# A change to a kernel

A Trainium2 kernel in raw Bass. Each change is traced through the code before it is run; then its result is given, and at the end why.

## The inputs

The reference program's inputs, by name, type and shape:

~~~text
x: float32 [8, 112, 256]
ctx_1024: float32 [8, 375, 256]
mask_Bx1xS2_ik0: int32 [8, 1, 375]
L0_attn_in_proj_w: float32 [1024, 256]
L0_attn_conv_w: float32 [512, 1, 4]
L0_attn_conv_b: float32 [512]
L0_attn_x_proj_w: float32 [96, 512]
L0_attn_dt_head_w: float32 [512, 64]
L0_attn_dt_head_b: float32 [512]
L0_attn_out_proj_w: float32 [256, 512]
L0_attn_D: float32 [512]
L0_xattn_Wq: float32 [256, 256]
L0_xattn_bq: float32 [256]
L0_xattn_Wk: float32 [256, 256]
L0_xattn_bk: float32 [256]
L0_xattn_Wv: float32 [256, 256]
L0_xattn_bv: float32 [256]
L0_xattn_Wo: float32 [256, 256]
L0_xattn_bo: float32 [256]
L0_ffn_gate_w: float32 [8, 256]
L0_ffn_shared_gate: float32 [512, 256]
L0_ffn_shared_up: float32 [512, 256]
L0_ffn_shared_down: float32 [256, 512]
L0_ffn_r_gate: float32 [8, 512, 256]
L0_ffn_r_up: float32 [8, 512, 256]
L0_ffn_r_down: float32 [8, 256, 512]
~~~

## The kernel

This version passes the check below. Parts that the changes do not touch are left out, as marked.

~~~python
import numpy as np
import concourse.bass as bass
from concourse import mybir
from contextlib import ExitStack
B, L, DM = 8, 112, 256
DI, N, R, W = 512, 16, 64, 4
S2 = 375
H, DK = 16, 16
F, E = 512, 8
P = 128
C = DI // P
MC = DM // P
T = B * L
HT = T // 2
HL = L // 2
# ... lines 16 to 21 stand in the diff
ARENA = 21500
TURN = 8
LEAD = 2
# ... lines 25 to 28 left out
I32 = mybir.dt.int32
ALU = mybir.AluOpType
ACT = mybir.ActivationFunctionType
AX = mybir.AxisListType
def spread(ap, axis, n):
    a = ap.unsqueeze(axis)
    shape = list(a.shape)
    shape[axis] = n
    return a.broadcast_to(shape)
def decoder_kernel(nc, io, out):
    with ExitStack() as ctx:
        def sb(name, shape, dt=F32):
            return ctx.enter_context(nc.sbuf_tensor(name, shape, dt))
        def sem(name):
            return ctx.enter_context(nc.semaphore(name))
        bank = [ctx.enter_context(nc.psum_tensor(f"bank{i}", [P, 512], F32)) for i in range(8)]
        ident = sb("ident", [P, P])
        neg_ident = sb("neg_ident", [P, P])
        ones = sb("ones", [P, P])
# ... lines 48 to 58 left out
        step_gain = sb("step_gain", [P, L])
        conv_w = sb("conv_w", [P, C, W])
        vecs = sb("vecs", [P, 3, C])
# ... lines 62 to 72 stand in the diff
        def field(n):
            at_rec[0] += n
            return slice(at_rec[0] - n, at_rec[0])
        MASKS = N
# ... lines 77 to 83 stand in the diff
        ks_all = arena[:, 0:L * BN].rearrange("p (t n) -> p t n", t=L)
        m_g = sb("m_g", [P, C, N + 1, B])
        m_b = sb("m_b", [P, C, P])
        s_b = sb("s_b", [P, C, P])
        outer = sb("outer", [P, C, BN])
# ... lines 89 to 109 left out
        at = [0]
        def take(n):
            at[0] += n
            assert at[0] <= ARENA, at[0]
            return arena[:, at[0] - n:at[0]]
# ... lines 115 to 123 left out
        k_sq = take(L * B).rearrange("p (t b) -> p t b", b=B)
        ks_t = take(P)[0:L, :]
        kd_row = y_a[:, 0:LP].rearrange("p t c b -> p (t c b)")[:, 0:L * N].rearrange("p (t n) -> p t n", n=N)
        sp_a = x_in.rearrange("p c t b -> p (c t b)")[:, 0:HL * C * B]
        sp_e = x_in.rearrange("p c t b -> p (c t b)")[:, HL * C * B:2 * HL * C * B]
# ... lines 129 to 140 stand in the diff
        at[0] = 0
        y_g = take(C * T).rearrange("p (c b t) -> p c b t", c=C, b=B)
        prob_t = [y_g.rearrange("p c b t -> p (c b t)")[:, i * KC * 4 * L:(i + 1) * KC * 4 * L]
# ... lines 144 to 151 stand in the diff
        row_max = [take(P) for _ in range(2)]
        o_raw = take(4 * L).rearrange("p (g q) -> p g q", g=4)
        assert at[0] <= L * BN
        rec_flat = rec[:, :, :].rearrange("p t f -> p (t f)")
        k_t = [rec_flat[:, i * 4 * S2:(i + 1) * 4 * S2].rearrange("p (g s) -> p g s", g=4) for i in range(2)]
        v_at, v_n = 2 * 4 * S2, KC * H * 32
        v_t = [rec_flat[:, v_at + i * v_n:v_at + (i + 1) * v_n].rearrange("p (k h e) -> p k h e", k=KC, h=H) for i in range(2)]
        mask_f = rec_flat[:, v_at + 2 * v_n:v_at + 2 * v_n + S2]
        q_s = eps_a[:, :, :, :].rearrange("p t c b -> p (t c b)").rearrange("p (g t) -> p g t", g=4)
        mask_i = [sb(f"mask_i{i}", [P, S2], I32) for i in range(2)]
# ... lines 162 to 185 stand in the diff
        conv_ready, conv_step, x_ready = sem("conv_ready"), sem("conv_step"), sem("x_ready")
        lo_ready, lo_moved = sem("lo_ready"), sem("lo_moved")
        kq_ready, kq_moved = sem("kq_ready"), sem("kq_moved")
        dt_ready, sp_act, sp_dve = sem("dt_ready"), sem("sp_act"), sem("sp_dve")
        tab, row_done, row_moved = sem("tab"), sem("row_done"), sem("row_moved")
        kt_ready, kt_moved, sq_ready, sq_moved = sem("kt_ready"), sem("kt_moved"), sem("sq_ready"), sem("sq_moved")
        base_ready, err_ready, g_ready, y_saved = sem("base_ready"), sem("err_ready"), sem("g_ready"), sem("y_saved")
        e_copied, a_ready, mgm_ready = sem("e_copied"), sem("a_ready"), sem("mgm_ready")
        mg_ready, ur_ready, v_ready = sem("mg_ready"), sem("ur_ready"), sem("v_ready")
        trace1_ready, gram1_ready, spread_ready = sem("trace1_ready"), sem("gram1_ready"), sem("spread_ready")
        trace_ready, gram_ready, bd_ready = sem("trace_ready"), sem("gram_ready"), sem("bd_ready")
# ... lines 197 to 202 left out
        now_ready, ma0_ready = sem("now_ready"), sem("ma0_ready")
        att_in, ctx_in = sem("att_in"), [sem("ctx_in0"), sem("ctx_in1")]
        y_step, yb_half, yb_ready, proj_ready, qb_ready = sem("y_step"), sem("yb_half"), sem("yb_ready"), sem("proj_ready"), sem("qb_ready")
        h1_ready, h2_ready, ln, std_ready, x1_ready = sem("h1_ready"), sem("h2_ready"), sem("ln"), sem("std_ready"), sem("x1_ready")
        x1b_ready, x1t_ready, x1t_moved, x1t_copied = sem("x1b_ready"), sem("x1t_ready"), sem("x1t_moved"), sem("x1t_copied")
        kp_ready, kp_moved, vp_ready, vp_moved = sem("kp_ready"), sem("kp_moved"), sem("vp_ready"), sem("vp_moved")
        qp_ready, q_moved, q_copied, msk = sem("qp_ready"), sem("q_moved"), sem("q_copied"), sem("msk")
        qbd_ready, sc_ready, max_ready, mxt_ready = sem("qbd_ready"), sem("sc_ready"), sem("max_ready"), sem("mxt_ready")
        qa_ready, qmx_ready, st_ready, exp_ready = sem("qa_ready"), sem("qmx_ready"), sem("st_ready"), sem("exp_ready")
        pv_ready, o_copied, ot_ready, inv_ready, att_ready = sem("pv_ready"), sem("o_copied"), sem("ot_ready"), sem("inv_ready"), sem("att_ready")
        cleared = sem("cleared")
# ... lines 214 to 231 stand in the diff
                sp.dma_start(dst[:, :], io[name]).then_inc(const_in, 16)
            sp.dma_start(block_mask[:, :, :], io["c_bmask"]).then_inc(const_in, 16)
            sp.dma_start(pick[:, :], io["c_pick"]).then_inc(const_in, 16)
            sp.dma_start(spread_u[:, :], io["c_spread"]).then_inc(const_in, 16)
            sp.dma_start(tile_mask[:, :], io["c_tile"]).then_inc(const_in, 16)
            sp.dma_start(xt, io["xt"]).then_inc(pre_in, 16)
            sp.dma_start(w_in, io["w_in"]).then_inc(pre_in, 16)
            sp.dma_start(conv_w[:, :, :], io["conv_w"]).then_inc(const_in, 16)
            sp.dma_start(vecs[:, :, :], io["vecs"]).then_inc(const_in, 16)
            sp.dma_start(w_dt_lo, io["w_lo"]).then_inc(const_in, 16)
            sp.dma_start(w_k, io["w_k"]).then_inc(const_in, 16)
            sp.dma_start(w_q, io["w_q"]).then_inc(const_in, 16)
            sp.dma_start(w_dt, io["w_dt"]).then_inc(const_in, 16)
            sp.dma_start(w_out[:, :, :], io["w_out"]).then_inc(const_in, 16)
            sp.dma_start(bias_qk[:, :, :], io["bias_qk"]).then_inc(const_in, 16)
            sp.dma_start(bias_rows[:, :, :], io["bias_rows"]).then_inc(const_in, 16)
            sp.wait_ge(kt_moved, 1)
            sp.dma_start(ks_dram, ks_t).then_inc(k_out, 16)
            sp.wait_ge(k_out, 16)
            sp.wait_ge(sp_dve, 2 * 6)
            sp.wait_ge(row_moved, 4)
            sp.wait_ge(sq_moved, 2)
            for q in range(4):
# ... lines 255 to 272 stand in the diff
            sp.wait_ge(y_out, 16 * B)
        @block.tensor
        def _(pe):
            mm = nc.tensor.matmul
# ... lines 277 to 353 left out
            zeros = m_b[:, :, :].rearrange("p c n -> p (c n)")
# ... lines 355 to 451 left out
            def batch(b, par, loads, first=False, last=False):
                nxt = b + 1
                for g in range(4):
# ... lines 455 to 475 left out
                    if last:
                        pe.wait_ge(qa_ready, LEAD + b * 4 + (g + 1))
                    else:
                        pe.wait_ge(kp_moved, LEAD + nxt * 4 + (g + 1))
                    if g < 3:
                        turn_max(b, g + 1)
# ... lines 482 to 488 stand in the diff
            for k in range(KC):
                v_project(0, 0, k, bank[1 + k])
            pe.wait_ge(yb_ready, 1)
            pe.wait_ge(yb_half, 2)
# ... lines 493 to 499 left out
            def turn_rows(src, ready, done, first_bank):
                for b in range(B):
                    if ready is not None:
                        pe.wait_ge(ready, b + 1)
                    for m in range(MC):
                        last = nc.tensor.transpose(bank[first_bank + 2 * m + b // 4][:, (b % 4) * L:(b % 4 + 1) * L],
                                                   src[0:L, b, m * P:(m + 1) * P], ident[0:L, 0:L])
                    last.then_inc(done, 1)
# ... lines 508 to 537 left out
            turn_rows(x2, x2_ready, x2t_ready, 0)
            pe.wait_ge(x2t_moved, 2)
            pe.wait_ge(x2t_copied, 2)
            for b in range(B):
                for m in range(MC):
# ... lines 543 to 584 stand in the diff
            dve.wait_ge(const_in, 16 * 19)
            v.memset(x_in[:, :, 0:W - 1, :], 0.0).then_inc(zeroed, 1)
            v.memset(x_a[:, L:LP], 0.0).then_inc(zeroed, 1)
            v.memset(kq[:, L:LP, 0:B], 0.0).then_inc(zeroed, 1)
            v.memset(kq[:, 0:2, B:2 * B], 0.0).then_inc(zeroed, 1)
            v.memset(rec[:, L - 1, F_NEXT.start:F_TINY.start], 0.0).then_inc(zeroed, 1)
            v.memset(m_g[:, :, :, :], 0.0).then_inc(zeroed, 1)
            v.memset(m_b[:, :, :], 0.0).then_inc(zeroed, 1)
            v.memset(s_b[:, :, :], 0.0).then_inc(zeroed, 1)
# ... lines 594 to 600 left out
            for c in range(C):
# ... lines 602 to 610 left out
                for w in range(W):
                    win = x_in[:, c, w:w + L, :].rearrange("p t b -> p (t b)")
                    if w == 0:
                        ins = v.tensor_scalar(acc_c, win, conv_w[:, c, 0:1], None, ALU.mult)
                    else:
                        dve.wait_ge(conv_step, c * W + w)
                        ins = v.scalar_tensor_tensor(acc_c, win, conv_w[:, c, w:w + 1], acc_c, ALU.mult, ALU.add)
# ... lines 618 to 754 left out
            def layer_norm(src, src_ready, rows_per, dst, n, done):
                for b in range(B):
                    dve.wait_ge(src_ready, b // rows_per + 1)
                    v.bn_stats(stat[0:L, 6 * b:6 * b + 6], src[0:L, b, :]).then_inc(ln, 1)
                for b in range(B):
                    dve.wait_ge(ln, n * 17 + b + 1)
                    v.bn_aggr(mean_var[:, b, :], stat[0:L, 6 * b:6 * b + 6]).then_inc(ln, 1)
                dve.wait_ge(std_ready, n + 1)
                v.reciprocal(stat[0:L, 160:168], stat[0:L, 64:72]).then_inc(ln, 1)
                dve.wait_ge(ln, n * 17 + 17)
                for b in range(B):
                    v.tensor_scalar(dst[0:L, b, :], src[0:L, b, :], mean_var[:, b, 0:1], stat[0:L, 160 + b:161 + b],
                                    ALU.subtract, ALU.mult).then_inc(done, 1)
# ... lines 768 to 825 left out
            for c in range(C):
                v.scalar_tensor_tensor(y_g[:, c], x_a[:, 0:L, c, :].rearrange("p t b -> p b t"), vecs[:, 2, c:c + 1],
                                       y_a[:, 2:LP, c, :].rearrange("p t b -> p b t"), ALU.mult, ALU.add).then_inc(y_step, 1)
            dve.wait_ge(y_step, C)
            for c in range(2, C):
                ins = v.tensor_tensor(y_g[:, c], y_g[:, c], z_a[:, :, c, :].rearrange("p t b -> p b t"), ALU.mult)
            ins.then_inc(yb_ready, 1)
            v.tensor_scalar(q_bias, bias_qk[:, 0, :], DK ** -0.5, None, ALU.mult).then_inc(qb_ready, 1)
            dve.wait_ge(cleared, 4)
            prepare_mask(0, 0, 1)
            for g in range(4):
# ... lines 837 to 843 stand in the diff
                                xb[0:L, 2 * j:2 * j + 2, :], ALU.add).then_inc(h1_ready, 1)
            layer_norm(h1, h1_ready, 2, x1, 0, x1_ready)
            for hf in range(2):
                dve.wait_ge(x1t_ready, 4 * hf + 4)
                v.tensor_copy(x1t[:, 1, hf * HT:(hf + 1) * HT], bank[6 + hf][:, 0:HT]).then_inc(x1t_moved, 1)
            dve.wait_ge(qb_ready, 1)
            for hf in range(2):
                for g in range(2, 4):
                    dve.wait_ge(qp_ready, 4 * hf + g + 1)
                    v.tensor_scalar(q_s[:, g, hf * HT:(hf + 1) * HT], bank[4 * hf + g][:, 0:HT], DK ** -0.5,
                                    q_bias[:, g:g + 1], ALU.mult, ALU.add).then_inc(q_moved, 1)
# ... lines 855 to 864 left out
            def move_turned(dst, ready, moved):
                for hf in range(2):
                    dve.wait_ge(ready, 4 * hf + 4)
                    v.tensor_copy(dst[:, 1, hf * HT:(hf + 1) * HT], bank[2 + hf][:, 0:HT]).then_inc(moved, 1)
# ... lines 869 to 878 left out
            v.tensor_reduce(top_logit[0:L, :], logits, AX.X, ALU.max).then_inc(top, 1)
            dve.wait_ge(top, 1)
            v.tensor_tensor(lg[0:L], logits, spread(top_logit[0:L, :], 2, E), ALU.is_equal).then_inc(top, 1)
            dve.wait_ge(top, 2)
            v.tensor_tensor(lg[0:L], lg[0:L], spread(tie_rank[0:L, :], 1, B), ALU.mult).then_inc(top, 1)
            dve.wait_ge(top, 3)
# ... lines 885 to 918 stand in the diff
            act.wait_ge(const_in, 16 * 19)
            for c in range(C):
                act.wait_ge(conv_step, (c + 1) * W)
                a(x_a[:, 0:L, c, :], conv[:, c % 2, :].rearrange("p (t b) -> p t b", b=B), ACT.Silu,
                  bias=vecs[:, 0, c:c + 1]).then_inc(x_ready, 1)
            for n in range(2 * C):
                c, hf = n // 2, n % 2
                act.wait_ge(xz_ready, 2 * C + n + 1)
                a(z_a[:, hf * HL:(hf + 1) * HL, c, :], bank[n % 4][:, 0:HT].rearrange("p (t b) -> p t b", b=B),
                  ACT.Silu).then_inc(z_done, 1)
# ... lines 929 to 962 left out
            def move_turned(dst, ready, moved, first_bank):
                for hf in range(2):
                    act.wait_ge(ready, 4 * hf + 4)
                    nc.scalar.copy(dst[:, 0, hf * HT:(hf + 1) * HT], bank[first_bank + hf][:, 0:HT]).then_inc(moved, 1)
# ... lines 967 to 982 left out
            for hf in range(2):
                for g in range(2):
                    act.wait_ge(qp_ready, 4 * hf + g + 1)
                    a(q_s[:, g, hf * HT:(hf + 1) * HT], bank[4 * hf + g][:, 0:HT], ACT.Identity,
                      bias=q_bias[:, g:g + 1], scale=DK ** -0.5).then_inc(q_copied, 1)
            batch(0, first=True)
            with act.Fori(1, B) as b:
                batch(b)
            copy_values(B - 1)
            move_turned(at_t, att_t_ready, att_copied, 0)
            deviation(1)
# ... lines 994 to 1008 stand in the diff
            pool.wait_ge(zeroed, 12)
            pool.wait_ge(ks_in, 64)
            pool.wait_ge(row_moved, 4)
            pool.wait_ge(tab, 8)
            with pool.Fori(0, L // 2) as i:
                for par in range(2):
# ... lines 1015 to 1017 left out
                    nc.gpsimd.tensor_copy(now[par][:, 0:REC], rec[:, bass.ds(t, 1), :].rearrange("p o f -> p (o f)")).then_inc(now_ready, 1)
# ... lines 1019 to 1027 left out
                    nc.gpsimd.tensor_tensor(flat_m, flat_m, outer[:, 1:C, :], ALU.add).then_inc(ma_ready, 1)
# ... lines 1029 to 1031 left out
                nc.gpsimd.memset(v_t[par][:, :, :, DK:], 1.0).then_inc(cleared, 1)
                nc.gpsimd.memset(row_max[par], 0.0).then_inc(cleared, 1)
            for c in range(2):
# ... lines 1035 to 1045 stand in the diff
                nc.gpsimd.tensor_tensor(q_bd[g % 2], spread(q_s[:, g, bass.ds(b * L, L)], 1, 4),
                                        spread(head_rows, 2, L), ALU.mult).then_inc(qbd_ready, 1)
            def q_max_blocks(b, g, fresh=False):
                pool.wait_ge(qa_ready, LEAD + b * 4 + (g + 1))
                if not fresh:
                    pool.wait_ge(st_ready, LEAD + b * 4 * KC + KC * (g - 1))
# ... lines 1052 to 1068 left out
            nc.gpsimd.tensor_tensor(xb[0:L], x1[0:L], spread(bias_rows[0:L, 1, :], 1, B), ALU.add).then_inc(x1b_ready, 1)
            q_max_blocks(0, 0, fresh=True)
            batch(0, first=True)
# ... lines 1072 to 1088 stand in the diff
    small = np.zeros((P, 64), f)
    small[:, 0:8] = (p[:, None] % B == np.arange(B))
    small[:, 8:12] = (p[:, None] // 32 == np.arange(4))
    small[:, 16:32] = (p[:, None] // B == np.arange(N))
    small[:, 32:48] = NS_A * small[:, 16:32]
    mask_row, max_row = p % 32 == DK, p % 32 == DK + 1
    small[:, 48] = np.where(mask_row, NEG, np.where(max_row, 0.0, 1.0))
# ... lines 1096 to 1101 stand in the diff
    row_of = 32 * (np.arange(C * B) // B) + np.arange(C * B) % B
    pick = np.concatenate([p[:, None] == row_of, p[:, None] == row_of + B], 1).astype(f)
    return {
        "c_ident": np.eye(P, dtype=f), "c_neg": -np.eye(P, dtype=f), "c_ones": np.ones((P, P), f),
# ... lines 1106 to 1111 stand in the diff
    return w.reshape(-1, n, w.shape[-1]).transpose(1, 0, 2)
def _pad_heads(w):
# ... lines 1114 to 1119 stand in the diff
    i = {k.replace("L0_", ""): np.asarray(a) for k, a in inputs.items()}
    x = i["x"]
    xp = i["attn_x_proj_w"]
    bq, bk = _pad_heads(i["xattn_bq"]), _pad_heads(i["xattn_bk"])
    bq.reshape(H, 32)[:, DK] = DK ** 0.5
    bk.reshape(H, 32)[:, DK] = 1.0
    bk.reshape(H, 32)[:, DK + 1] = 1.0
    arrays = {
# ... lines 1128 to 1139 left out
        "wq": _chunks(_pad_heads(i["xattn_Wq"]).T),
        "wk": _chunks(_pad_heads(i["xattn_Wk"]).T),
        "wv": _chunks(i["xattn_Wv"].T),
        "wo": _chunks(i["xattn_Wo"].T),
# ... lines 1144 to 1152 stand in the diff
    sent, io = {}, {}
    for name, a in arrays.items():
        a = np.ascontiguousarray(a)
        sent[f"in_{name}"] = a
        io[name] = nc.dram_tensor(f"in_{name}", a.shape, mybir.dt.from_np(a.dtype), kind="ExternalInput").ap()
# ... lines 1158 to 1161 left out
~~~

## The check

Each version is built for the chip and then run in the instruction-level simulator with its race detector on. The run must end, and the outputs must be finite and agree with the reference within bounds. A version can fail by a data race, a semaphore race, a deadlock, NaN or inf, wrong values, a read of memory that it has not written, or a refusal by the build. The simulator fills memory that was never written with NaN and refuses most reads of bytes that still belong to an earlier tile. The race detector takes semaphore waits and drains, with what follows from them, as order. Queue order serves between TensorE's matmuls and transposes, except in the row-tile case below; on another engine it does not order a compute instruction's write after an earlier compute instruction's read, whatever the distance. It also counts as data races, when nothing orders them, two engines on one PSUM bank and 32-partition quadrant, reads included; two matmuls from different row tiles of one tiling mode into one bank and quadrant; and two Pool instructions in which different Q7 cores both read or both write the same 16 partitions, the cores being counted from each operand's start partition. A wait on an engine's compute instruction covers its earlier compute instructions. Most reads of SBUF or PSUM bytes last written under another tensor's name are refused, padding included.

## Change 1, to the kernel above

~~~diff
--- before.py
+++ after.py
@@ -16,6 +16,8 @@
 BN = B * N
 KC = 3
 KW = S2 // KC
+NT = (T + E * (P - 1)) // P
+EW = MC * 2 * F + C * DM
 LP = L + 2
 BETA = 0.9
 NS_A, NS_B, NS_C = 3.4445, -4.775, 2.0315
@@ -62,11 +64,21 @@
         bias_qk = sb("bias_qk", [P, 2, 4])
         bias_rows = sb("bias_rows", [P, 2, DM])
         w_out = sb("w_out", [P, C, DM])
-        x_a = sb("x_a", [P, LP, C, B])
-        z_a = sb("z_a", [P, L, C, B])
-        eps_a = sb("eps_a", [P, L, C, B])
-        y_a = sb("y_a", [P, LP, C, B])
-        kq = sb("kq", [P, LP, 2 * B])
+        tables = sb("tables", [P, E * EW])
+        t_at = [0]
+        def table(t, *dims):
+            n = int(np.prod(dims))
+            t_at[0] += t * n
+            flat = tables[:, t_at[0] - t * n:t_at[0]]
+            if len(dims) == 2:
+                return flat.rearrange("p (t c b) -> p t c b", t=t, c=dims[0])
+            return flat.rearrange("p (t n) -> p t n", t=t)
+        y_a = table(LP, C, B)
+        x_a = table(LP, C, B)
+        z_a = table(L, C, B)
+        kq = table(LP, 2 * B)
+        assert t_at[0] >= E // 2 * EW
+        eps_a = table(L, C, B)
         k_col = sb("k_col", [P, L])
         ks_col = sb("ks_col", [P, L])
         at_rec = [0]
@@ -77,7 +89,8 @@
         F_COL, F_TRACE, F_ROW, F_NEXT = field(1), field(N + 1), field(N), field(N)
         F_AK, F_TINY, F_KQ = field(1), field(1), field(2 * B)
         REC = at_rec[0]
-        rec = sb("rec", [P, L, REC])
+        rec = table(L, REC)
+        assert t_at[0] <= E * EW
         now_all = [sb(f"now{i}", [P, MASKS + REC + 2 * B]) for i in range(2)]
         now = [x[:, MASKS:] for x in now_all]
         arena = sb("arena", [P, ARENA])
@@ -129,12 +142,13 @@
         sp_u = xt.rearrange("p m t -> p (m t)")[:, 0:HL * C * B]
         sp_l = w_in.rearrange("p m t -> p (m t)")[:, 0:HL * C * B]
         at[0] = L * BN
+        wo = take(MC * DM).rearrange("p (m e) -> p m e", m=MC)
+        w_gate = take(MC * E).rearrange("p (m e) -> p m e", m=MC)
+        xb = take(B * DM).rearrange("p (b d) -> p b d", b=B)
+        shared_at = at[0]
         wq = take(MC * 512).rearrange("p (m e) -> p m e", m=MC)
         wk = take(MC * 512).rearrange("p (m e) -> p m e", m=MC)
         wv = take(MC * DM).rearrange("p (m e) -> p m e", m=MC)
-        wo = take(MC * DM).rearrange("p (m e) -> p m e", m=MC)
-        w_gate = take(MC * E).rearrange("p (m e) -> p m e", m=MC)
-        xb = take(B * DM).rearrange("p (b d) -> p b d", b=B)
         ctx_t = [take(MC * S2).rearrange("p (m s) -> p m s", m=MC) for _ in range(2)]
         stat = take(168)
         row_inv = take(H)
@@ -144,8 +158,9 @@
                   .rearrange("p (k q) -> p k q", k=KC) for i in range(2)]
         x1t = take(MC * T).rearrange("p (m t) -> p m t", m=MC)
         x1 = take(B * DM).rearrange("p (b d) -> p b d", b=B)
+        att = take(B * DM).rearrange("p (b d) -> p b d", b=B)
         h1 = take(B * DM).rearrange("p (b d) -> p b d", b=B)
-        att = take(B * DM).rearrange("p (b d) -> p b d", b=B)
+        hid_at = at[0] - B * DM
         q_bd = [take(4 * L).rearrange("p (h q) -> p h q", h=4) for _ in range(2)]
         q_mx = [take(4 * L).rearrange("p (h q) -> p h q", h=4) for _ in range(2)]
         q_aug = [take(L) for _ in range(2)]
@@ -162,24 +177,40 @@
         q_bias = small[:, 60:64]
         x2 = xb
         at_t = x1t
-        x2t = q_s[:, 0:MC, :]
+        x2t = arena[:, 0:MC * T].rearrange("p (m t) -> p m t", m=MC)
         xs = att
         acc = x1
         lg, top_logit, top_rank = stat[:, 96:160].rearrange("p (b e) -> p b e", b=B), stat[:, 80:88], stat[:, 88:96]
         score = stat[:, 72:80]
         onehot = sb("onehot", [P, B, E])
-        xst = rec_flat[:, 0:MC * T].rearrange("p (m t) -> p m t", m=MC)
-        hid = rec_flat[:, MC * T:MC * T + C * T].rearrange("p (c t) -> p c t", c=C)
-        gate = arena[:, 0:2 * HT].rearrange("p (u t) -> p u t", u=2)
-        z_flat = z_a[:, :, :, :].rearrange("p t c b -> p (t c b)")
-        wg = z_flat[:, 0:MC * F].rearrange("p (m f) -> p m f", m=MC)
-        wu = z_flat[:, MC * F:2 * MC * F].rearrange("p (m f) -> p m f", m=MC)
-        wd = y_a[:, 0:2 * C * DM // (C * B)].rearrange("p t c b -> p (t c b)").rearrange("p (s c d) -> p s c d", s=2, c=C)
-        wg2 = x_a[:, 0:32].rearrange("p t c b -> p (t c b)").rearrange("p (m f) -> p m f", m=MC)
-        wu2 = x_a[:, 32:64].rearrange("p t c b -> p (t c b)").rearrange("p (m f) -> p m f", m=MC)
-        wg_s, wu_s = [wg, wg2], [wu, wu2]
-        fin = x_a[:, 64:72].rearrange("p t c b -> p (t c b)")
-        stat3 = x_a[:, 80:82].rearrange("p t c b -> p (t c b)")
+        shared = arena[:, shared_at:shared_at + EW]
+        wg = shared[:, 0:MC * F].rearrange("p (m f) -> p m f", m=MC)
+        wu = shared[:, MC * F:2 * MC * F].rearrange("p (m f) -> p m f", m=MC)
+        wd = shared[:, 2 * MC * F:EW].rearrange("p (c d) -> p c d", c=C)
+        hid = arena[:, hid_at:hid_at + C * T].rearrange("p (c t) -> p c t", c=C)
+        gate = arena[:, MC * T:MC * T + 2 * HT].rearrange("p (u t) -> p u t", u=2)
+        w_r = tables[:, :].rearrange("p (e w f) -> p e w f", e=E, f=F)
+        rows_in = [arena[:, MC * T + 2 * HT + i * DM:MC * T + 2 * HT + (i + 1) * DM] for i in range(2)]
+        x1t_flat = x1t.rearrange("p m t -> p (m t)")
+        rows_t = [x1t_flat[:, i * DM:(i + 1) * DM] for i in range(2)]
+        hid_t = [x1t_flat[:, 2 * DM + i * F:2 * DM + (i + 1) * F] for i in range(2)]
+        silu_r = [m_b[:, :, :].rearrange("p c n -> p (c n)"), s_b[:, :, :].rearrange("p c n -> p (c n)")]
+        hid_r = [outer[:, :, :].rearrange("p c n -> p (c n)"), w_out[:, 0:2, :].rearrange("p c n -> p (c n)")]
+        y_r = [w_out[:, 2, :], w_out[:, 3, :]]
+        route_c = sb("route_c", [P, 112])
+        before_e, tile_start, tile_no, digit = (route_c[:, 0:64], route_c[:, 64:72], route_c[:, 72:72 + NT],
+                                                route_c[:, 96:96 + NT])
+        earlier = sb("earlier", [P, L])
+        route = arena[:, hid_at + C * T:hid_at + C * T + 512]
+        r_tot, r_pre, r_pos = route[:, 0:64], route[:, 64:128], route[:, 128:192]
+        r_cmp, r_tri = route[:, 192:256], route[:, 256:320]
+        r_end_cmp = route[:, 320:320 + NT * E]
+        r_cnt, r_tiles, r_base, r_end, r_slot = (route[:, 432 + 8 * i:440 + 8 * i] for i in range(5))
+        r_tile = route[:, 472:472 + NT]
+        slot_i = sb("slot_i", [P, B], I32)
+        expert_i = sb("expert_i", [P, 2], I32)
+        rows_dram = nc.dram_tensor("rows_dram", [NT * P, DM], F32, kind="Internal").ap()
+        out_dram = nc.dram_tensor("out_dram", [NT * P, DM], F32, kind="Internal").ap()
         const_in, pre_in, k_out, ks_in = sem("const_in"), sem("pre_in"), sem("k_out"), sem("ks_in")
         zeroed = sem("zeroed")
         xz_ready, x_moved, z_done = sem("xz_ready"), sem("x_moved"), sem("z_done")
@@ -214,18 +245,23 @@
         att_t_ready, att_moved, att_copied = sem("att_t_ready"), sem("att_moved"), sem("att_copied")
         wo_ready, x2_ready, x2t_ready, x2t_moved, x2t_copied = sem("wo_ready"), sem("x2_ready"), sem("x2t_ready"), sem("x2t_moved"), sem("x2t_copied")
         lg_ready, top, score_ready, xs_ready = sem("lg_ready"), sem("top"), sem("score_ready"), sem("xs_ready")
-        xst_ready, xst_moved, xst_copied = sem("xst_ready"), sem("xst_moved"), sem("xst_copied")
-        ffn_in = [sem("ffn_in0"), sem("ffn_in1")]
+        shared_in, routed_in, rows_zero, rows_out = sem("shared_in"), sem("routed_in"), sem("rows_zero"), sem("rows_out")
+        count_ready, route_step, route_ready = sem("count_ready"), sem("route_step"), sem("route_ready")
         gate_ready, up_ready, silu_ready, hid_ready = sem("gate_ready"), sem("up_ready"), sem("silu_ready"), sem("hid_ready")
-        down_ready, acc_ready, ln3, std3_ready = sem("down_ready"), sem("acc_ready"), sem("ln3"), sem("std3_ready")
-        y_ready, y_out, fin_free = sem("y_ready"), sem("y_out"), sem("fin_free")
+        down_ready, acc_ready = sem("down_ready"), sem("acc_ready")
+        rows_in_ready = [sem("rows_in0"), sem("rows_in1")]
+        turned, turned_moved, rg_ready, ru_ready = sem("turned"), sem("turned_moved"), sem("rg_ready"), sem("ru_ready")
+        rsilu_ready, rhid_ready, rht_ready, rht_moved = sem("rsilu_ready"), sem("rhid_ready"), sem("rht_ready"), sem("rht_moved")
+        ry_ready, ry_moved, tile_out, back_in = sem("ry_ready"), sem("ry_moved"), [sem("tile_out0"), sem("tile_out1")], sem("back_in")
+        sum_ready, y_ready, y_out = sem("sum_ready"), sem("y_ready"), sem("y_out")
         block = ctx.enter_context(nc.Block())
         @block.sync
         def _(sp):
             for s in (mb_ready, wbd_ready, pbd_ready, sb_ready, y_saved, w_ready, ma0_ready,
                       kp_ready, kp_moved, vp_ready, vp_moved, msk, qbd_ready, sc_ready, max_ready, mxt_ready,
                       qa_ready, qmx_ready, st_ready, exp_ready, pv_ready, o_copied, ot_ready, inv_ready, att_ready,
-                      down_ready, fin_free, hid_ready, acc_ready):
+                      turned, turned_moved, rsilu_ready, rhid_ready, rht_ready, rht_moved, ry_ready, ry_moved,
+                      rg_ready, ru_ready):
                 sp.sem_inc(s, LEAD)
             for dst, name in ((ident, "c_ident"), (neg_ident, "c_neg"), (ones, "c_ones"),
                               (block_ones, "c_block"), (small, "c_small"), (step_gain, "c_gain")):
@@ -255,18 +291,33 @@
                 n = L // 4
                 sp.dma_start(ks_all[:, q * n:(q + 1) * n, :],
                              ks_dram[q * n:(q + 1) * n, :].partition_broadcast(P)).then_inc(ks_in, 16)
+            sp.dma_start(route_c[:, :], io["c_route"]).then_inc(att_in, 16)
+            sp.dma_start(earlier[:, :], io["c_earlier"]).then_inc(att_in, 16)
+            sp.dma_start(rows_dram, io["c_zero"]).then_inc(rows_zero, 16)
             for dst, name in ((wq, "wq"), (wk, "wk"), (wv, "wv"), (wo, "wo"), (w_gate, "w_gate")):
                 sp.dma_start(dst, io[name]).then_inc(att_in, 16)
             sp.dma_start(xb[0:L], io["x"].rearrange("b t d -> t b d")).then_inc(att_in, 16)
             for b in range(2):
                 sp.dma_start(ctx_t[b], io["ctx_t"][b]).then_inc(ctx_in[b], 16)
                 sp.dma_start(mask_i[b][:, :], io["mask"][b].partition_broadcast(P)).then_inc(ctx_in[b], 16)
+            sp.wait_ge(yb_half, 2)
+            sp.wait_ge(yb_ready, 1)
+            for e in range(E // 2):
+                sp.dma_start(tables[:, e * EW:(e + 1) * EW], io["w_r"][e]).then_inc(routed_in, 16)
             for b in range(2, B):
                 sp.wait_ge(kp_ready, LEAD + (b - 1) * 4)
                 sp.wait_ge(vp_ready, LEAD + (b - 1) * KC)
                 sp.wait_ge(msk, LEAD + (b - 1) * 3)
                 sp.dma_start(ctx_t[b % 2], io["ctx_t"][b]).then_inc(ctx_in[b % 2], 16)
                 sp.dma_start(mask_i[b % 2][:, :], io["mask"][b].partition_broadcast(P)).then_inc(ctx_in[b % 2], 16)
+            sp.wait_ge(kp_ready, LEAD + B * 4)
+            sp.wait_ge(vp_ready, LEAD + B * KC)
+            sp.dma_start(shared, io["w_shared"]).then_inc(shared_in, 16)
+            sp.wait_ge(pv_ready, LEAD + B * 4)
+            sp.wait_ge(qa_ready, LEAD + B * 4)
+            sp.wait_ge(qbd_ready, LEAD + B * 4)
+            for e in range(E // 2, E):
+                sp.dma_start(tables[:, e * EW:(e + 1) * EW], io["w_r"][e]).then_inc(routed_in, 16)
             for b in range(B):
                 sp.wait_ge(y_ready, b + 1)
                 sp.dma_start(out[b], h1[0:L, b, :]).then_inc(y_out, 16)
@@ -482,7 +533,7 @@
                     elif not last:
                         turn_max(nxt, 0)
             pe.wait_ge(y_saved, LEAD + LP)
-            pe.wait_ge(att_in, 16 * 6)
+            pe.wait_ge(att_in, 16 * 8)
             pe.wait_ge(ctx_in[0], 32)
             for g in range(4):
                 k_project(0, 0, g, bank[4 + g])
@@ -543,42 +594,84 @@
                     last = mm(bank[4][0:L, b * E:(b + 1) * E], x2t[:, m, b * L:(b + 1) * L], w_gate[:, m, :],
                               start=(m == 0), stop=(m == MC - 1))
             last.then_inc(lg_ready, 1)
-            turn_rows(xs, xs_ready, xst_ready, 0)
-            def expert(n, s, src):
-                for f in range(C):
-                    for hf in range(2):
-                        k = f * 2 + hf
-                        if k < 2:
-                            pe.wait_ge(hid_ready, LEAD + n * 8 + 0)
-                        else:
-                            pe.wait_ge(hid_ready, LEAD + n * 8 + (k - 1))
+            pe.wait_ge(top, 5)
+            one_hot = onehot[0:L].rearrange("p b e -> p (b e)")
+            mm(bank[5][0:L, 0:B * E], earlier[0:L, :], one_hot, start=True, stop=True).then_inc(count_ready, 1)
+            mm(bank[6][:, 0:B * E], ones[0:L, :], one_hot, start=True, stop=True).then_inc(count_ready, 1)
+            pe.wait_ge(shared_in, 16)
+            for f in range(C):
+                for hf in range(2):
+                    k = f * 2 + hf
+                    if k >= 2:
+                        pe.wait_ge(hid_ready, k - 1)
+                    for weights, to, ready in ((wg, bank[k % 2], gate_ready), (wu, bank[2 + k % 2], up_ready)):
                         for m in range(MC):
-                            last = mm(bank[k % 2][:, 0:HT], wg_s[s][:, m, f * P:(f + 1) * P],
-                                      src[:, m, hf * HT:(hf + 1) * HT], start=(m == 0), stop=(m == MC - 1))
-                        last.then_inc(gate_ready, 1)
-                        for m in range(MC):
-                            last = mm(bank[2 + k % 2][:, 0:HT], wu_s[s][:, m, f * P:(f + 1) * P],
-                                      src[:, m, hf * HT:(hf + 1) * HT], start=(m == 0), stop=(m == MC - 1))
-                        last.then_inc(up_ready, 1)
-                pe.wait_ge(hid_ready, LEAD + n * 8 + 8)
-                for b in range(B):
-                    if b < 2:
-                        pe.wait_ge(acc_ready, LEAD + n * 8 + 0)
-                    else:
-                        pe.wait_ge(acc_ready, LEAD + n * 8 + (b - 1))
-                    for c in range(C):
-                        last = mm(bank[4 + b % 2][0:L, 0:DM], hid[:, c, b * L:(b + 1) * L], wd[:, s, c, :],
-                                  start=(c == 0), stop=(c == C - 1))
-                    last.then_inc(down_ready, 1)
-            pe.wait_ge(xst_moved, 2)
-            pe.wait_ge(xst_copied, 2)
-            pe.wait_ge(ffn_in[0], 48)
-            expert(0, 0, x2t)
-            with pe.Fori(0, E // 2) as i:
-                pe.wait_ge(ffn_in[1], (i + 1) * 48)
-                expert(i * 2 + 1, 1, xst)
-                pe.wait_ge(ffn_in[0], (i + 2) * 48)
-                expert(i * 2 + 2, 0, xst)
+                            last = mm(to[:, 0:HT], weights[:, m, f * P:(f + 1) * P],
+                                      x2t[:, m, hf * HT:(hf + 1) * HT], start=(m == 0), stop=(m == MC - 1))
+                        last.then_inc(ready, 1)
+            pe.wait_ge(route_ready, 1)
+            for b in range(B):
+                if b == 0:
+                    pe.wait_ge(hid_ready, 7)
+                if b == B // 2 - 1:
+                    pe.wait_ge(hid_ready, 8)
+                if b >= 2:
+                    pe.wait_ge(acc_ready, b - 1)
+                for c in range(C):
+                    last = mm(bank[4 + b % 2][0:L, 0:DM], hid[:, c, b * L:(b + 1) * L], wd[:, c, :],
+                              start=(c == 0), stop=(c == C - 1))
+                last.then_inc(down_ready, 1)
+            def turn_in(par, j, loads):
+                pe.wait_ge(rows_in_ready[par], 16 * loads)
+                pe.wait_ge(turned_moved, LEAD + j)
+                for m in range(MC):
+                    last = nc.tensor.transpose(bank[7][:, m * P:(m + 1) * P], rows_in[par][:, m * P:(m + 1) * P], ident[:, :])
+                last.then_inc(turned, 1)
+            def gate_up(par, j, turn):
+                pe.wait_ge(turned_moved, LEAD + j + 1)
+                pe.wait_ge(rhid_ready, LEAD + j - 1)
+                e = (experts[par] >> (turn * 3)) & (E - 1)
+                for first_w, to, ready in ((0, bank[par], rg_ready), (MC, bank[2 + par], ru_ready)):
+                    for m in range(MC):
+                        last = mm(to[:, :], rows_t[par][:, m * P:(m + 1) * P],
+                                  w_r[:, bass.ds(e, 1), first_w + m, :].rearrange("p o f -> p (o f)"),
+                                  start=(m == 0), stop=(m == MC - 1))
+                    last.then_inc(ready, 1)
+            def turn_hidden(par, j):
+                pe.wait_ge(rhid_ready, LEAD + j + 1)
+                pe.wait_ge(rht_moved, LEAD + j)
+                for c in range(C):
+                    last = nc.tensor.transpose(bank[4][:, c * P:(c + 1) * P], hid_r[par][:, c * P:(c + 1) * P], ident[:, :])
+                last.then_inc(rht_ready, 1)
+            def down(par, j, turn):
+                pe.wait_ge(rht_moved, LEAD + j + 1)
+                pe.wait_ge(ry_moved, LEAD + j - 1)
+                e = (experts[par] >> (turn * 3)) & (E - 1)
+                for c in range(C):
+                    last = mm(bank[5 + par][:, 0:DM], hid_t[par][:, c * P:(c + 1) * P],
+                              w_r[:, bass.ds(e, 1), 2 * MC + c // 2, (c % 2) * DM:(c % 2 + 1) * DM].rearrange("p o f -> p (o f)"),
+                              start=(c == 0), stop=(c == C - 1))
+                last.then_inc(ry_ready, 1)
+            def tile(par, j, turn, loads):
+                gate_up(par, j, turn)
+                turn_hidden(1 - par, j - 1)
+                turn_in(1 - par, j + 1, loads)
+                down(1 - par, j - 1, turn if par == 1 else turn - 1)
+            pe.wait_ge(acc_ready, B)
+            turn_in(0, 0, 1)
+            pe.wait_ge(routed_in, 16 * E)
+            pe.wait_ge(route_ready, 2)
+            experts = [pe.value_load(expert_i[0:1, u:u + 1], min_val=0, max_val=E ** (NT // 2) - 1) for u in range(2)]
+            gate_up(0, 0, 0)
+            turn_in(1, 1, 1)
+            with pe.Fori(0, NT // 2 - 1) as i:
+                tile(1, i * 2 + 1, i, i + 2)
+                tile(0, i * 2 + 2, i + 1, i + 2)
+            gate_up(1, NT - 1, NT // 2 - 1)
+            turn_hidden(0, NT - 2)
+            down(0, NT - 2, NT // 2 - 1)
+            turn_hidden(1, NT - 1)
+            down(1, NT - 1, NT // 2 - 1)
         @block.vector
         def _(dve):
             v = nc.vector
@@ -837,7 +930,7 @@
                 move_k(0, 0, g, bank[4 + g])
             for k in range(KC):
                 move_v(0, 0, k, bank[1 + k])
-            dve.wait_ge(att_in, 16 * 6)
+            dve.wait_ge(att_in, 16 * 8)
             for j in range(B // 2):
                 dve.wait_ge(proj_ready, 2 * j + 2)
                 v.tensor_tensor(h1[0:L, 2 * j:2 * j + 2, :], bank[j][0:L, :].rearrange("p (b d) -> p b d", b=2),
@@ -885,34 +978,61 @@
             v.tensor_reduce(top_rank[0:L, :], lg[0:L], AX.X, ALU.max).then_inc(top, 1)
             dve.wait_ge(top, 4)
             v.tensor_tensor(onehot[0:L], lg[0:L], spread(top_rank[0:L, :], 2, E), ALU.is_equal).then_inc(top, 1)
-            dve.wait_ge(score_ready, 1)
+            def by(ap, n=B):
+                return ap.rearrange("p (b e) -> p b e", b=n)
+            step = [0]
+            def after(ins):
+                ins.then_inc(route_step, 1)
+                step[0] += 1
+                dve.wait_ge(route_step, step[0])
+            dve.wait_ge(count_ready, 2)
+            after(v.tensor_copy(r_tot, bank[6][:, 0:B * E]))
+            v.tensor_reduce(r_cnt, by(r_tot).rearrange("p b e -> p e b"), AX.X, ALU.add).then_inc(route_step, 1)
+            v.memset(r_pre[:, 0:E], 0.0).then_inc(route_step, 1)
+            step[0] += 2
+            dve.wait_ge(route_step, step[0])
+            after(v.tensor_tensor(by(r_cmp, E), spread(r_cnt, 2, E), spread(tile_start, 1, E), ALU.is_gt))
+            after(v.tensor_reduce(r_tiles, by(r_cmp, E), AX.X, ALU.add))
+            after(v.tensor_tensor(by(r_tri, E), spread(r_tiles, 1, E), by(before_e, E), ALU.mult))
+            after(v.tensor_reduce(r_base, by(r_tri, E), AX.X, ALU.add))
+            for b in range(1, B):
+                after(v.tensor_tensor(r_pre[:, b * E:(b + 1) * E], r_pre[:, (b - 1) * E:b * E], r_tot[:, (b - 1) * E:b * E], ALU.add))
+            after(v.scalar_tensor_tensor(by(r_pre), spread(r_base, 1, B), float(P), by(r_pre), ALU.mult, ALU.add))
+            after(v.tensor_tensor(r_pos[0:L, :], bank[5][0:L, 0:B * E], r_pre[0:L, :], ALU.add))
+            after(v.tensor_tensor(by(r_pos)[0:L], by(r_pos)[0:L], onehot[0:L], ALU.mult))
+            after(v.tensor_reduce(r_slot[0:L, :], by(r_pos)[0:L], AX.X, ALU.add))
+            v.tensor_copy(slot_i[0:L, :], r_slot[0:L, :]).then_inc(route_ready, 1)
+            after(v.tensor_tensor(r_end, r_base, r_tiles, ALU.add))
+            after(v.tensor_tensor(by(r_end_cmp, NT), spread(r_end, 1, NT), spread(tile_no, 2, E), ALU.is_le))
+            after(v.tensor_reduce(r_tile, by(r_end_cmp, NT), AX.X, ALU.add))
+            after(v.tensor_scalar(r_tile, r_tile, float(E - 1), None, ALU.min))
+            after(v.tensor_tensor(r_tile, r_tile, digit, ALU.mult))
+            after(v.tensor_reduce(r_cnt[:, 0:2], r_tile.rearrange("p (k u) -> p u k", u=2), AX.X, ALU.add))
+            v.tensor_copy(expert_i[:, :], r_cnt[:, 0:2]).then_inc(route_ready, 1)
+            for k in range(8):
+                f, hf = k // 2, k % 2
+                dve.wait_ge(up_ready, k + 1)
+                dve.wait_ge(silu_ready, k + 1)
+                v.tensor_tensor(hid[:, f, hf * HT:(hf + 1) * HT], bank[2 + k % 2][:, 0:HT], gate[:, k % 2, :],
+                                ALU.mult).then_inc(hid_ready, 1)
             for b in range(B):
-                v.tensor_scalar(xs[0:L, b, :], x2[0:L, b, :], score[0:L, b:b + 1], None, ALU.mult).then_inc(xs_ready, 1)
-            move_turned(xst, xst_ready, xst_moved)
-            def expert(n, shared):
-                for k in range(8):
-                    f, hf = k // 2, k % 2
-                    dve.wait_ge(up_ready, n * 8 + (k + 1))
-                    dve.wait_ge(silu_ready, n * 8 + (k + 1))
-                    if k == 0:
-                        dve.wait_ge(down_ready, LEAD + n * 8)
-                    v.tensor_tensor(hid[:, f, hf * HT:(hf + 1) * HT], bank[2 + k % 2][:, 0:HT], gate[:, k % 2, :],
-                                    ALU.mult).then_inc(hid_ready, 1)
-                for b in range(B):
-                    dve.wait_ge(down_ready, LEAD + n * 8 + (b + 1))
-                    if shared:
-                        ins = v.tensor_tensor(acc[0:L, b, :], bank[4 + b % 2][0:L, 0:DM], x2[0:L, b, :], ALU.add)
-                    else:
-                        dve.wait_ge(acc_ready, LEAD + n * 8 - (7 - b))
-                        ins = v.scalar_tensor_tensor(acc[0:L, b, :], bank[4 + b % 2][0:L, 0:DM],
-                                                     onehot[0:L, b, bass.ds(n - 1, 1)], acc[0:L, b, :], ALU.mult, ALU.add)
-                    ins.then_inc(acc_ready, 1)
-            dve.wait_ge(top, 5)
-            expert(0, True)
-            with dve.Fori(1, E + 1) as n:
-                expert(n, False)
-            dve.wait_ge(acc_ready, LEAD + 9 * 8)
-            layer_norm(acc, x2_ready, 1, h1, 2, y_ready)
+                dve.wait_ge(down_ready, b + 1)
+                v.tensor_tensor(acc[0:L, b, :], bank[4 + b % 2][0:L, 0:DM], x2[0:L, b, :], ALU.add).then_inc(acc_ready, 1)
+            def routed_tile(par, j):
+                dve.wait_ge(ru_ready, LEAD + j + 1)
+                dve.wait_ge(rsilu_ready, LEAD + j + 1)
+                dve.wait_ge(rht_ready, LEAD + j - 1)
+                v.tensor_tensor(hid_r[par], bank[2 + par][:, :], silu_r[par], ALU.mult).then_inc(rhid_ready, 1)
+                dve.wait_ge(rht_ready, LEAD + j + 1)
+                dve.wait_ge(ry_ready, LEAD + j - 1)
+                v.tensor_copy(hid_t[par], bank[4][:, :]).then_inc(rht_moved, 1)
+            with dve.Fori(0, NT // 2) as i:
+                routed_tile(0, i * 2)
+                routed_tile(1, i * 2 + 1)
+            for b in range(B):
+                dve.wait_ge(back_in, 16 * (b + 1))
+                v.tensor_tensor(acc[0:L, b, :], acc[0:L, b, :], att[0:L, b, :], ALU.add).then_inc(sum_ready, 1)
+            layer_norm(acc, sum_ready, 1, h1, 2, y_ready)
         @block.scalar
         def _(act):
             a = nc.scalar.activation
@@ -994,15 +1114,47 @@
             move_turned(x2t, x2t_ready, x2t_copied, 0)
             act.wait_ge(top, 1)
             a(score[0:L, :], top_logit[0:L, :], ACT.Sigmoid).then_inc(score_ready, 1)
-            move_turned(xst, xst_ready, xst_copied, 0)
-            with act.Fori(0, E + 1) as n:
-                for k in range(8):
-                    act.wait_ge(gate_ready, n * 8 + (k + 1))
-                    if k >= 2:
-                        act.wait_ge(hid_ready, LEAD + n * 8 + (k - 1))
-                    else:
-                        act.wait_ge(hid_ready, LEAD + n * 8)
-                    a(gate[:, k % 2, :], bank[k % 2][:, 0:HT], ACT.Silu).then_inc(silu_ready, 1)
+            act.wait_ge(x2_ready, B)
+            act.wait_ge(score_ready, 1)
+            for b in range(B):
+                a(xs[0:L, b, :], x2[0:L, b, :], ACT.Copy, scale=score[0:L, b:b + 1]).then_inc(xs_ready, 1)
+            for k in range(8):
+                act.wait_ge(gate_ready, k + 1)
+                if k >= 2:
+                    act.wait_ge(hid_ready, k - 1)
+                a(gate[:, k % 2, :], bank[k % 2][:, 0:HT], ACT.Silu).then_inc(silu_ready, 1)
+            def move_rows(par, j):
+                act.wait_ge(turned, LEAD + j + 1)
+                act.wait_ge(ru_ready, LEAD + j - 1)
+                nc.scalar.copy(rows_t[par], bank[7][:, 0:DM]).then_inc(turned_moved, 1)
+            def silu_rows(par, j):
+                act.wait_ge(rg_ready, LEAD + j + 1)
+                act.wait_ge(rhid_ready, LEAD + j - 1)
+                a(silu_r[par], bank[par][:, :], ACT.Silu).then_inc(rsilu_ready, 1)
+            def move_out(par, j, stored):
+                act.wait_ge(ry_ready, LEAD + j + 1)
+                if stored is not None:
+                    act.wait_ge(tile_out[par], 16 * stored)
+                nc.scalar.copy(y_r[par], bank[5 + par][:, 0:DM]).then_inc(ry_moved, 1)
+            move_rows(0, 0)
+            silu_rows(0, 0)
+            move_rows(1, 1)
+            silu_rows(1, 1)
+            move_rows(0, 2)
+            move_out(0, 0, None)
+            silu_rows(0, 2)
+            move_rows(1, 3)
+            move_out(1, 1, None)
+            with act.Fori(1, NT // 2 - 1) as i:
+                silu_rows(1, i * 2 + 1)
+                move_rows(0, i * 2 + 2)
+                move_out(0, i * 2, i)
+                silu_rows(0, i * 2 + 2)
+                move_rows(1, i * 2 + 3)
+                move_out(1, i * 2 + 1, i)
+            silu_rows(1, NT - 1)
+            move_out(0, NT - 2, NT // 2 - 1)
+            move_out(1, NT - 1, NT // 2 - 1)
             deviation(2)
         @block.gpsimd
         def _(pool):
@@ -1035,11 +1187,6 @@
                 pool.wait_ge(y_step, c + 1)
                 nc.gpsimd.tensor_tensor(y_g[:, c], y_g[:, c], z_a[:, :, c, :].rearrange("p t b -> p b t"),
                                         ALU.mult).then_inc(yb_half, 1)
-            pool.wait_ge(yb_half, 2)
-            pool.wait_ge(yb_ready, 1)
-            pool.dma_start(wg_s[0], io["w_g"][0]).then_inc(ffn_in[0], 16)
-            pool.dma_start(wu_s[0], io["w_u"][0]).then_inc(ffn_in[0], 16)
-            pool.dma_start(wd[:, 0], io["w_d"][0]).then_inc(ffn_in[0], 16)
             def q_blocks(b, g, fresh=False):
                 if not fresh:
                     pool.wait_ge(sc_ready, LEAD + b * H + 4 * (g - 1))
@@ -1072,17 +1219,34 @@
             with pool.Fori(1, B - 1) as b:
                 batch(b)
             batch(B - 1, last=True)
-            with pool.Fori(0, E // 2) as i:
-                for u in range(2):
-                    s = (1 + u) % 2
-                    if u == 0:
-                        pool.wait_ge(down_ready, LEAD + i * 2 * B)
-                    else:
-                        pool.wait_ge(down_ready, LEAD + (i * 2 + 1) * B)
-                    e = i * 2 + (1 + u)
-                    pool.dma_start(wg_s[s], io["w_g"][bass.ds(e, 1)].rearrange("o p m f -> (o p) m f")).then_inc(ffn_in[s], 16)
-                    pool.dma_start(wu_s[s], io["w_u"][bass.ds(e, 1)].rearrange("o p m f -> (o p) m f")).then_inc(ffn_in[s], 16)
-                    pool.dma_start(wd[:, s], io["w_d"][bass.ds(e, 1)].rearrange("o p c d -> (o p) c d")).then_inc(ffn_in[s], 16)
+            pool.wait_ge(rows_zero, 16)
+            pool.wait_ge(route_ready, 1)
+            for b in range(B):
+                pool.wait_ge(xs_ready, b + 1)
+                pool.indirect_dma_start(rows_dram, bass.IndirectOffsetOnAxis(ap=slot_i[0:L, b:b + 1], axis=0),
+                                        xs[0:L, b, :], None).then_inc(rows_out, 16)
+            pool.wait_ge(rows_out, 16 * B)
+            def load_rows(par, j):
+                pool.dma_start(rows_in[par], rows_dram[bass.ds(j * P, P), :]).then_inc(rows_in_ready[par], 16)
+            def store_rows(par, j):
+                pool.wait_ge(ry_moved, LEAD + j + 1)
+                pool.dma_start(out_dram[bass.ds(j * P, P), :], y_r[par]).then_inc(tile_out[par], 16)
+            load_rows(0, 0)
+            load_rows(1, 1)
+            with pool.Fori(0, NT // 2 - 1) as i:
+                pool.wait_ge(turned, LEAD + i * 2 + 1)
+                load_rows(0, i * 2 + 2)
+                pool.wait_ge(turned, LEAD + i * 2 + 2)
+                load_rows(1, i * 2 + 3)
+                store_rows(0, i * 2)
+                store_rows(1, i * 2 + 1)
+            store_rows(0, NT - 2)
+            store_rows(1, NT - 1)
+            for par in range(2):
+                pool.wait_ge(tile_out[par], 16 * (NT // 2))
+            for b in range(B):
+                pool.indirect_dma_start(att[0:L, b, :], None, out_dram,
+                                        bass.IndirectOffsetOnAxis(ap=slot_i[0:L, b:b + 1], axis=0)).then_inc(back_in, 16)
 def _constants():
     f = np.float32
     p = np.arange(P)
@@ -1096,6 +1260,11 @@
     small[:, 49] = np.where(mask_row, -NEG, np.where(max_row, 1.0, 0.0))
     small[:, 50] = EPS
     small[:, 52:60] = E - np.arange(E)
+    route = np.zeros((P, 112), f)
+    route[:, 96:96 + NT] = E ** (np.arange(NT) // 2)
+    route[:, 0:64] = (np.arange(E)[None, :] < np.arange(E)[:, None]).reshape(-1)
+    route[:, 64:72] = P * np.arange(E)
+    route[:, 72:72 + NT] = np.arange(NT)
     gain = np.float64(BETA) ** -np.arange(L)
     block = (p[:, None] % B == p[None, :] % B).astype(f)
     used = p[:, None] % 32 < B
@@ -1106,6 +1275,7 @@
         "c_block": block, "c_small": small, "c_bmask": block.reshape(P, N, B),
         "c_pick": pick, "c_spread": (used & (p[:, None] % 32 == p[None, :] % B)).astype(f),
         "c_tile": (used & (p[:, None] % 32 == np.arange(B))).astype(f),
+        "c_route": route, "c_earlier": (p[:, None] < np.arange(L)).astype(f), "c_zero": np.zeros((NT * P, DM), f),
         "c_gain": np.broadcast_to(gain, (P, L)).astype(f),
     }
 def _chunks(w, n=P):
@@ -1114,6 +1284,8 @@
     out = np.zeros((H, 32) + w.shape[1:], w.dtype)
     out[:, :DK] = w.reshape((H, DK) + w.shape[1:])
     return out.reshape((H * 32,) + w.shape[1:])
+def _expert(gate, up, down):
+    return np.concatenate([_chunks(w.T).reshape(P, -1) for w in (gate, up, down)], axis=1)
 def kernel(**inputs):
     import concourse.bacc as bacc
     from concourse.bass_utils import run_bass_kernel_spmd as run
@@ -1144,9 +1316,8 @@
         "w_gate": _chunks(i["ffn_gate_w"].T),
         "ctx_t": i["ctx_1024"].transpose(0, 2, 1).reshape(B, MC, P, S2).transpose(0, 2, 1, 3),
         "mask": i["mask_Bx1xS2_ik0"].reshape(B, S2),
-        "w_g": np.stack([_chunks(w.T) for w in [i["ffn_shared_gate"], *i["ffn_r_gate"]]]),
-        "w_u": np.stack([_chunks(w.T) for w in [i["ffn_shared_up"], *i["ffn_r_up"]]]),
-        "w_d": np.stack([_chunks(w.T) for w in [i["ffn_shared_down"], *i["ffn_r_down"]]]),
+        "w_shared": _expert(i["ffn_shared_gate"], i["ffn_shared_up"], i["ffn_shared_down"]),
+        "w_r": np.stack([_expert(*w) for w in zip(i["ffn_r_gate"], i["ffn_r_up"], i["ffn_r_down"])]),
         **_constants(),
     }
     nc = bacc.Bacc("TRN2", target_bir_lowering=False, num_devices=1)
~~~

### Trace

**1. Hunks in order.**
- Constants: NT = (896+1016)//128 = 14, EW = 2048+1024 = 3072.
- `tables` [P, 24576] now holds y_a, x_a, z_a, kq, eps_a and rec.
- The arena order changes: wo, w_gate and xb come before `shared_at`; att and h1 swap.
- x2t, hid, rows_in, rows_t, hid_t and the route buffers become arena views, and gate moves within the arena. silu_r, hid_r and y_r alias m_b, s_b, outer and w_out. Two DRAM buffers are added.
- Semaphores: new ones, some in pairs; `back_in` is single. The LEAD list changes.
- SP: route constants, zeroing of rows_dram, expert and shared loads. att_in becomes 16*8.
- PE: counts in banks 5 and 6, shared expert, 14 routed tiles on banks 0-7.
- DVE: routing arithmetic, hid, routed tiles, final sum. ACT: xs, silu, moves. Pool: scatter, tile loads and stores, gather. Host: packed weights.

**2. Do the tables fit?** y_a 3648, x_a 3648, z_a 3584 and kq 1824 give 12704 ≥ 12288. eps_a brings 16288. REC = 1+17+16+16+1+1+16 = 68, so rec adds 7616 and ends at 23904 ≤ 24576. Growth is 672 words for tables, plus about 0.9 KB of constants. The full SBUF total needs allocations that are left out.

**3. Do early expert loads hit live data?** Experts 0-3 cover words 0..12287: y_a, x_a, z_a and part of kq. SP waits `yb_half` 2 and `yb_ready` 1, after the last printed reads of y_a, x_a and z_a. PE's kq readers are left out. Experts 4-7 cover q_s and rec; SP waits pv_ready, qa_ready and qbd_ready at LEAD+32. The PV reads of v_t, the earlier score reads of k_t and Pool's q_s reads lie behind those.

**4. The shared weights.** shared_at = 14336+512+16+2048 = 16912, end 19984. That covers wq, wk, wv (to 19472) and 512 words of ctx_t[0]. `kp_ready` LEAD+32 and `vp_ready` LEAD+24 close those PE reads. stat starts at 20972, and wo and xb lie below 16912.

**5. Arena views.** x2t 0..1792, gate to 2688, rows_in to 3200, x1t 3584..5376, x1 to 7424, att to 9472, hid 9472..13056, route to 13568. hid covers h1, q_bd and most of q_mx, dead once x2 exists. The final h1 write follows all `down_ready`. These views stay within one tensor name.

**6. Routing arithmetic.** Bank 5 gives earlier tokens in the batch; r_pre adds earlier batches and 128*base. The largest tile count is 14 and no expert needs more than 7 tiles, so 8 comparisons suffice. The packed number is below 8^7 = 2097152, exact in fp32. Each dependent DVE op passes through `after`. `digit` 96:110 and `r_end_cmp` 320:432 fit. r_pos takes only one PSUM operand.

**7. Shared expert.** For k=2 PE waits hid_ready 1, so bank 0 and bank 2 are free. b=0 waits 7 (k=0,2,4,6 done) and b=3 waits 8. Bank 4 logits were closed by `top` 5, and banks 5/6 by `route_ready` 1. hid_ready, down_ready and acc_ready left the LEAD list, and their waits use no LEAD.

**8. Routed pipeline, first trips.** PE order: turn 0, gate 0, turn 1, gate 1, hidden 0, turn 2, down 0, gate 2, hidden 1, turn 3, down 1. ACT's order move 0, silu 0, move 1, silu 1, move 2, out 0, silu 2, move 3, out 1 matches. Pool issues load 2 and load 3 before store 0, so no cycle forms. Middle, j=7: gate bank 1 needs rhid LEAD+6, meaning tile 5 is done. Last: PE i=5 does tiles 11 and 12 and turns row tile 13; gate_up(1,13,6) follows. Loads are 2+12 = 14.

**9. Buffer reuse.** rows_t waits ru_ready LEAD+j-1; silu_r waits rhid; hid_r waits rht_ready; hid_t waits ry_ready; y_r waits tile_out[par] 16*i. Each count names tile j-2. Bank 4 waits rht_moved LEAD+j, and banks 5/6 wait ry_moved LEAD+j-1.

**10. Are DMA counts met by only one set of increments?** att_in has 2+5+1 = 8 DMAs and is waited at 128, the total. const_in has 19 and is waited at the total. routed_in is waited at 128, rows_out at 128. rows_in_ready[par] takes the next load only after `turned`, which follows the previous load's wait. tile_out[par] takes its next store after ry_moved, which follows `act.wait_ge(tile_out[par], 16*stored)`. All of these are unambiguous.

**11. The gather.** Pool runs `for b in range(B): pool.indirect_dma_start(att[0:L, b, :], ...).then_inc(back_in, 16)` with no wait between issues. Eight DMAs can be in flight on one semaphore. DVE waits `back_in, 16 * (b + 1)`: 16 for b=0, 32 for b=1, up to 128 for b=7. Does the queue make 16 mean gather 0? "DMA: Bandwidth & Descriptors" in the Trainium skill says the SDMA engines finish independently, SWDGE posts one increment from each of 16, and two in-flight DMAs sharing a semaphore let a later one's increments fill an earlier one's count. It asks for one semaphore per in-flight slot. With 15 increments of gather 0 and one of gather 1, the value is 16 while part of att[:,0] is unwritten. Only b=7 is the full total. Different increments can therefore meet the waits for b=0..6.

**12. Could something else order it?** Before the add, DVE waits nothing but back_in. Pool's earlier waits (tile_out 112 each) close the out_dram stores, not the gathers. rows_out closes the scatter's read of att, so only the gather-to-add edge is loose.

**13. Remaining places.** `layer_norm(acc, sum_ready, ...)` drops the x2_ready wait. mean_var reads from pass 1 are still covered, since PE's transposes waited for x2 and DVE waited on later PE work. `w_r` indices: gate 0-1, up 2-3, down 4+c//2, matching the host packing. xs on ACT waits score_ready and x2_ready.

**14. Weighing.** Layout, routing, banks and tile loops close. What remains is back_in: seven partial-total waits over eight unordered DMAs. That structure exists on every schedule, and it is a semaphore race before it is a data race on att. Values would probably look right in the simulator. The forecast is that the race detector rejects those waits; the doubt is whether it takes same-queue DMAs as ordered.

Verdict before the run: it fails with a semaphore race (chance of passing: 19 in 100).

### Result

The version failed with a semaphore race.

~~~text
SemaphoreRace: DVE (I-2983) waits for semaphore $241 back_in >= 16, which can be met by Pool (I-3735) (incremented it to 16) and also by Pool (I-3756) (incremented it to 128): on hardware the wait may pass after either.
~~~

## Trying a fix

Step 11 found it: DVE's first back_in wait, >= 16, can be met by Pool I-3735, which brings $241 to 16, or by I-3756, which brings it to 128. One wait for 16 * B before att is read supplies the full total without seven more semaphores.

~~~diff
--- before.py
+++ after.py
@@ -1030,6 +1030,6 @@
                 routed_tile(0, i * 2)
                 routed_tile(1, i * 2 + 1)
+            dve.wait_ge(back_in, 16 * B)
             for b in range(B):
-                dve.wait_ge(back_in, 16 * (b + 1))
                 v.tensor_tensor(acc[0:L, b, :], acc[0:L, b, :], att[0:L, b, :], ALU.add).then_inc(sum_ready, 1)
             layer_norm(acc, sum_ready, 1, h1, 2, y_ready)
~~~

Eight gathers add 16 each, so 128 is reached only when all have landed, and every add of att comes after that wait. rows_out is already waited at its total in the same way. No semaphore or space is added, and neither before nor between the gathers does Pool wait for anything that DVE does after this wait, so no cycle forms. The risk is a hidden second fault, perhaps in the indirect DMAs on DRAM or in left-out readers of reused buffers. Chance of passing: 80 in 100.

The patched version passed the check.

The run confirms that waiting for `16 * B` closes the fault and that no second one lay behind it in the check; the patched version was not run on a chip. It adds more order than needed: the adds for b=0 to b=6 now wait for later gathers too. The routed tiles, scatter and gather stay as the change set them, and the printed lines show no other place to mend.

## Why change 1 failed

A wait on a semaphore shared by DMAs issued without waits or drains between them is certain only at their full total. The rule comes from the message, and the Trainium skill page that step 11 names supports it. Before the change these lines needed no such wait: expert results reached `acc` from PSUM, ordered by `down_ready` and `acc_ready`. A chip could be harmed too: an add could read stale `att`, as the skill page reports for this pattern on trn2; that is not run.

The trace in hindsight. The forecast before the first run was right. Step 11 decided it with "Only b=7 is the full total", and step 12 holds: nothing else joins gather and add. The totals recount: 8 DMAs on `att_in`, 19 on `const_in`, 14 row loads, and 112 on each `tile_out`. One sentence of step 6 is too wide: the reduce into `r_cnt` and the memset of `r_pre` do not pass through `after`, but one printed wait on `route_step` covers both before their results are read. The result settles the doubt in step 14: the detector does not take these DMAs of one queue as ordered. Left-out lines limited step 2 (full SBUF total) and step 3 (PE's `kq` readers); the patched version changes neither, so no fault there met the check.

To carry over. When a change issues several DMAs without waits between them on one semaphore, check each consumer's wait: a value below the total in flight does not name a particular DMA, even when all come from one queue.
